# First full version of a pre-LayerNorm masked graph-attention layer in raw Bass: split-fp16 matmuls, DMA transposes and a per-engine loop over pairs of query tiles

A Trainium2 kernel in raw Bass, reviewed for correctness before it was run.

## The reference

~~~python
import numpy as np
import jax
import jax.numpy as jnp
def _softmax(x, axis=-1):
    return jax.nn.softmax(x, axis=axis)
def _gelu(x):
    return jax.nn.gelu(x, approximate=True)
def _silu(x):
    return jax.nn.silu(x)
def _sigmoid(x):
    return jax.nn.sigmoid(x)
def _layernorm(x, axis=-1, eps=1e-05):
    m = jnp.mean(x, axis=axis, keepdims=True)
    v = jnp.var(x, axis=axis, keepdims=True)
    return (x - m) / jnp.sqrt(v + eps)
def _scatter_add(tgt, idx, src, axis=0):
    return tgt.at[idx].add(src)
def _segment_sum(src, seg, n):
    return jax.ops.segment_sum(src, seg, n)
kernel_name = 'mk_adj_preln_d1_adj_r2_fc8ceb'
def setup_inputs(seed: int=0):
    np.random.seed(seed)
    _w = jnp.asarray
    def _rec_inputs():
        import jax
        import jax.numpy as jnp
        _gk = jax.random.key(seed)
        x = -0.0002928 + 1 * jax.random.normal(jax.random.fold_in(_gk, 1), (4096, 256), jnp.float32)
        _a = jax.random.bernoulli(jax.random.fold_in(_gk, 2), 0.00390625, (4096, 4096))
        adj = _a
        return (x, adj)
    x, adj = _rec_inputs()
    def _L0_gnn_setup():
        import jax, jax.numpy as jnp
        import numpy as np
        N = 4096
        D = 256
        NEG = -1e+30
        key = jax.random.key(seed)
        ks = jax.random.split(key, 5)
        neuron_states = jax.random.normal(ks[0], (N, D), dtype=jnp.float32)
        adjacency = jax.random.bernoulli(ks[1], 0.05, (N, N))
        Wq = jax.random.normal(ks[2], (D, D), dtype=jnp.float32) / np.sqrt(D)
        Wk = jax.random.normal(ks[3], (D, D), dtype=jnp.float32) / np.sqrt(D)
        Wv = jax.random.normal(ks[4], (D, D), dtype=jnp.float32) / np.sqrt(D)
        return {'neuron_states': neuron_states, 'adjacency': adjacency, 'Wq': Wq, 'Wk': Wk, 'Wv': Wv}
    _L0_gnn_all = _L0_gnn_setup()
    _L0_gnn_in = {k: v for k, v in _L0_gnn_all.items() if k in ('Wq', 'Wk', 'Wv')}
    del _L0_gnn_all
    return {'x': x, 'adj': adj, 'L0_gnn_Wq': _L0_gnn_in['Wq'], 'L0_gnn_Wk': _L0_gnn_in['Wk'], 'L0_gnn_Wv': _L0_gnn_in['Wv']}
def reference(x, adj, L0_gnn_Wq, L0_gnn_Wk, L0_gnn_Wv):
    import jax
    import jax.numpy as jnp
    def _L0_gnn_ref(neuron_states, adjacency, Wq, Wk, Wv):
        import jax, jax.numpy as jnp
        import numpy as np
        N = 4096
        D = 256
        NEG = -1e+30
        q = neuron_states @ Wq.T
        k = neuron_states @ Wk.T
        v = neuron_states @ Wv.T
        mask = adjacency.T
        scores = jnp.where(mask, q @ k.T, NEG)
        attn = jax.nn.softmax(scores, axis=1)
        attn = jnp.where(mask, attn, 0.0)
        return attn @ v
    h = jnp.maximum(_layernorm(x, axis=-1), 0.0)
    x = x + _L0_gnn_ref(h, adj, L0_gnn_Wq, L0_gnn_Wk, L0_gnn_Wv)
    return x
_drawn_inputs = setup_inputs
def setup_inputs(seed=0):
    import zlib
    import numpy as np
    out = dict(_drawn_inputs(seed))
    spreads = {}
    factors = {}
    for name, (base, spread) in spreads.items():
        noise = np.random.default_rng([zlib.crc32(name.encode()), seed]).standard_normal(out[name].shape)
        drawn = base * np.exp(spread * noise) if base else spread * noise
        out[name] = jnp.asarray(drawn.astype(out[name].dtype))
    for name, factor in factors.items():
        out[name] = (out[name] * factor).astype(out[name].dtype)
    return out
~~~

## The kernel

A first version; none has passed the check yet.

The kernel normalises x, applies ReLU, and keeps the transposed result on chip as an fp16 high and low part. Scores then come from h (WqᵀWk) hᵀ with nearly fp32 accuracy. Each trip handles 256 query rows as two interleaved tiles: the adjacency is transposed as 16-bit words, so the two bytes of a word mask the two tiles, and the exponentials are split and transposed by DMA before they weigh v. All five engines run their own loop over pairs, with the weighting of one pair overlapping the scores of the next, ordered by counting semaphores.

~~~python
import math
from contextlib import ExitStack
import concourse.bass as bass
from concourse import mybir
ALU = mybir.AluOpType
ACT = mybir.ActivationFunctionType
AX_X = mybir.AxisListType.X
F32 = mybir.dt.float32
F16 = mybir.dt.float16
BF16 = mybir.dt.bfloat16
U8 = mybir.dt.uint8
U16 = mybir.dt.uint16
P = 128
LN_EPS = 1e-5
MASKED = 1e30
NO_EDGE_MAX = -1e29
OPERAND_SCALE = 1024.0
SQUARES_FLOOR = 1e-30
LOG_P_SCALE = 14 * math.log(2.0)
def attention_layer(nc, x, adj, Wq, Wk, Wv, out):
    N, D = x.shape
    KC = D // P
    TILES = N // P
    PAIRS = TILES // 2
    SEG = 1024
    NSEG = N // SEG
    BANK = 512
    HALF = N // 2
    HC = HALF // P
    GROUP = 4
    GROUPS = TILES // GROUP
    assert KC == 2 and NSEG == 4 and GROUP * P == BANK
    adj_words = adj.bitcast(U16)
    x_chunks = x.rearrange("(c p) d -> p c d", p=P)
    x_pairs = x.rearrange("(b p two) d -> b p (two d)", p=P, two=2)
    out_pairs = out.rearrange("(b p two) d -> b p (two d)", p=P, two=2)
    with ExitStack() as ctx:
        def sb(name, shape, dt):
            return ctx.enter_context(nc.sbuf_tensor(name, shape, dt))
        def ps(name, shape):
            return ctx.enter_context(nc.psum_tensor(name, shape, F32))
        def sem(name):
            return ctx.enter_context(nc.semaphore(name))
        hT_hi = sb("hT_hi", [P, KC, N], F16)
        hT_lo = sb("hT_lo", [P, KC, N], F16)
        v_hilo = sb("v_hilo", [P, TILES, 2, D], F16)
        gT_hi = sb("gT_hi", [P, KC, 2 * P], F16)
        gT_lo = sb("gT_lo", [P, KC, 2 * P], F16)
        score = sb("score", [P, 2, N], F32)
        x_in = score[:, :, :].rearrange("p t (c d) -> p (t c) d", d=D)
        p_hi = sb("p_hi", [P, N], F16)
        p_lo = sb("p_lo", [P, N], F16)
        pT_hi = sb("pT_hi", [P, 2, TILES, P], F16)
        pT_lo = sb("pT_lo", [P, 2, TILES, P], F16)
        edge_words = sb("edge_words", [P, 1, N], U16)
        edge_bytes = edge_words[:, 0, :].bitcast(U8).rearrange("p (n two) -> p two n", two=2)
        edge_bias = sb("edge_bias", [P, 2, N], BF16)
        wq = sb("wq", [P, KC, D], F32)
        wk = sb("wk", [P, KC, D], F32)
        wv = sb("wv", [P, KC, D], F32)
        a_f = sb("a_f", [P, KC * D], F32)
        a_hi = sb("a_hi", [P, KC, D], F16)
        a_lo = sb("a_lo", [P, KC, D], F16)
        wvT_hi = sb("wvT_hi", [P, KC, D], F16)
        wvT_lo = sb("wvT_lo", [P, KC, D], F16)
        squares = sb("squares", [P, KC * D], F32)
        ident = sb("ident", [P, P], F32)
        ones = sb("ones", [P, P], F32)
        norm_diag = sb("norm_diag", [P, KC, P], F32)
        v_scale_row = sb("v_scale_row", [P, D], F32)
        sumsq = sb("sumsq", [P, 3], F32)
        norm = sb("norm", [P, 3], F32)
        inv_norm = sb("inv_norm", [P, 3], F32)
        score_scale = sb("score_scale", [P, 1], F32)
        stats = sb("stats", [P, TILES, 6], F32)
        mean_var = sb("mean_var", [P, TILES, 2], F32)
        var_eps = sb("var_eps", [P, TILES], F32)
        std = sb("std", [P, TILES], F32)
        rstd0 = sb("rstd0", [P, TILES], F32)
        newton = sb("newton", [P, TILES], F32)
        rstd = sb("rstd", [P, TILES], F32)
        seg_max = sb("seg_max", [P, NSEG], F32)
        row_max = sb("row_max", [P, 1], F32)
        neg_max = sb("neg_max", [P, 1], F32)
        exp_bias = sb("exp_bias", [P, 2], F32)
        half_sum = sb("half_sum", [P, 2, 2], F32)
        row_sum = sb("row_sum", [P, 1], F32)
        inv_sum = sb("inv_sum", [P, 2], F32)
        sum_hi = sb("sum_hi", [P, D], F32)
        sum_lo = sb("sum_lo", [P, D], F32)
        attn = sb("attn", [P, D], F32)
        x_res = sb("x_res", [P, 2 * D], F32)
        y = sb("y", [P, 2 * D], F32)
        seg_ps = [ps(f"seg_ps{i}", [P, SEG]) for i in range(2)]
        acc_ps = ps("acc_ps", [P, 2 * D])
        g_ps = ps("g_ps", [P, KC * 2 * P])
        w_ps = ps("w_ps", [P, KC * D])
        aux_ps = ps("aux_ps", [P, BANK])
        x_loaded = [sem(f"x_loaded{g}") for g in range(GROUPS)]
        weights_loaded = sem("weights_loaded")
        edges_loaded = sem("edges_loaded")
        x_res_loaded = sem("x_res_loaded")
        hi_transposed = [sem(f"hi_transposed{c}") for c in range(2)]
        lo_transposed = [sem(f"lo_transposed{c}") for c in range(2)]
        y_stored = sem("y_stored")
        zeroed = sem("zeroed")
        consts_ready = sem("consts_ready")
        product_ready = sem("product_ready")
        squares_ready = sem("squares_ready")
        total_ready = sem("total_ready")
        norms_ready = sem("norms_ready")
        wv_scaled = sem("wv_scaled")
        wvT_ready = sem("wvT_ready")
        wvT_hi_ready = sem("wvT_hi_ready")
        weights_split = sem("weights_split")
        a_hi_ready = sem("a_hi_ready")
        var_ready = sem("var_ready")
        std_ready = sem("std_ready")
        xn_ready = sem("xn_ready")
        xT_ready = sem("xT_ready")
        hT_hi_ready = sem("hT_hi_ready")
        hT_ready = sem("hT_ready")
        v_ps_ready = sem("v_ps_ready")
        v_hi_ready = sem("v_hi_ready")
        v_ready = sem("v_ready")
        g_ps_ready = sem("g_ps_ready")
        g_hi_ready = sem("g_hi_ready")
        g_ready = sem("g_ready")
        bias_ready = sem("bias_ready")
        scores_ready = sem("scores_ready")
        scores_masked = sem("scores_masked")
        max_ready = sem("max_ready")
        exp_ready = sem("exp_ready")
        hi_ready = sem("hi_ready")
        lo_ready = sem("lo_ready")
        weighted = sem("weighted")
        sums_ready = sem("sums_ready")
        attn_ready = sem("attn_ready")
        y_ready = sem("y_ready")
        dve_step = sem("dve_step")
        block = ctx.enter_context(nc.Block())
        @block.sync
        def _(sp):
            def load_x(g):
                sp.dma_start(x_in[:, g * GROUP:(g + 1) * GROUP, :],
                             x_chunks[:, g * GROUP:(g + 1) * GROUP, :]).then_inc(x_loaded[g], 16)
            load_x(0)
            load_x(1)
            for w_sb, w in ((wq, Wq), (wk, Wk), (wv, Wv)):
                sp.dma_start(w_sb[:, :, :], w.rearrange("(c p) d -> p c d", p=P)).then_inc(weights_loaded, 16)
            for g in range(2, GROUPS):
                load_x(g)
            def load_edges(b):
                sp.dma_start_transpose(edge_words[:, :, :],
                                       adj_words[:, bass.ds(b * P, P)]).then_inc(edges_loaded, 16)
            def transpose_parts(n, t, reused):
                if reused:
                    sp.wait_ge(weighted, n - 1)
                for part, partT, ready, done in ((p_hi, pT_hi, hi_ready, hi_transposed),
                                                 (p_lo, pT_lo, lo_ready, lo_transposed)):
                    for c in range(2):
                        sp.wait_ge(ready, 2 * n + c + 1)
                        sp.dma_start_transpose(partT[:, t, c * HC:(c + 1) * HC, :],
                                               part[:, c * HALF:(c + 1) * HALF]).then_inc(done[c], 16)
            def load_residual(b):
                sp.wait_ge(y_ready, 2 * b)
                sp.dma_start(x_res[:, :], x_pairs[bass.ds(b, 1), :, :].rearrange("b p d -> (b p) d")
                             ).then_inc(x_res_loaded, 16)
            def store(b):
                sp.wait_ge(y_ready, 2 * b + 2)
                sp.dma_start(out_pairs[bass.ds(b, 1), :, :].rearrange("b p d -> (b p) d"), y[:, :]
                             ).then_inc(y_stored, 16)
            def pair(b, first=False, last=False):
                if not last:
                    sp.wait_ge(bias_ready, 2 * b + 2)
                    load_edges(b + 1)
                if not first:
                    load_residual(b - 1)
                for t in range(2):
                    transpose_parts(2 * b + t, t, reused=not first)
                if not first:
                    store(b - 1)
            load_edges(0)
            pair(0, first=True)
            with sp.Fori(1, PAIRS - 1) as b:
                pair(b)
            pair(PAIRS - 1, last=True)
            load_residual(PAIRS - 1)
            store(PAIRS - 1)
            sp.wait_ge(y_stored, 16 * PAIRS)
        @block.gpsimd
        def _(pool):
            pool.memset(ident[:, :], 0.0).then_inc(zeroed, 1)
            pool.memset(ones[:, :], 1.0)
            pool.wait_ge(zeroed, 1)
            pool.affine_select(out=ident[:, :], in_=ident[:, :], compare_op=ALU.not_equal, fill=1.0,
                               base=0, pattern=[[-1, P]], channel_multiplier=1).then_inc(consts_ready, 1)
            def edge_bias_of(n, t, b, reused):
                pool.wait_ge(edges_loaded, 16 * b + 16)
                if reused:
                    pool.wait_ge(scores_masked, NSEG * (n - 1))
                pool.tensor_scalar(edge_bias[:, t, :], edge_bytes[:, t, :], -1.0, MASKED,
                                   ALU.add, ALU.mult).then_inc(bias_ready, 1)
            def finish(n, t, b):
                pool.wait_ge(sums_ready, n + 1)
                pool.tensor_tensor(attn[:, :], sum_hi[:, :], sum_lo[:, :], ALU.add).then_inc(attn_ready, 1)
                pool.wait_ge(attn_ready, n + 1)
                if t == 0:
                    pool.wait_ge(x_res_loaded, 16 * b + 16)
                    pool.wait_ge(y_stored, 16 * b)
                pool.tensor_tensor(y[:, t * D:(t + 1) * D], attn[:, :], x_res[:, t * D:(t + 1) * D],
                                   ALU.add).then_inc(y_ready, 1)
            def pair(b, first=False, last=False):
                for t in range(2):
                    if not first:
                        finish(2 * (b - 1) + t, t, b - 1)
                    if not last:
                        edge_bias_of(2 * (b + 1) + t, t, b + 1, reused=True)
            for t in range(2):
                edge_bias_of(t, t, 0, reused=False)
            pair(0, first=True)
            with pool.Fori(1, PAIRS - 1) as b:
                pair(b)
            pair(PAIRS - 1, last=True)
            for t in range(2):
                finish(2 * (PAIRS - 1) + t, t, PAIRS - 1)
        @block.scalar
        def _(act):
            def group_std(g):
                act.wait_ge(var_ready, g + 1)
                cols = slice(g * GROUP, (g + 1) * GROUP)
                act.activation(std[:, cols], var_eps[:, cols], ACT.Sqrt).then_inc(std_ready, 1)
            def group_hT_hi(g):
                act.wait_ge(xT_ready, g + 1)
                for k in range(KC):
                    last = act.activation(hT_hi[:, k, g * BANK:(g + 1) * BANK],
                                          seg_ps[g % 2][:, k * BANK:(k + 1) * BANK], ACT.Relu)
                last.then_inc(hT_hi_ready, 1)
            act.wait_ge(weights_loaded, 48)
            for k in range(KC):
                last = act.activation(squares[:, k * D:(k + 1) * D], wv[:, k, :], ACT.Square,
                                      accum_out=sumsq[:, 1 + k:2 + k])
            last.then_inc(squares_ready, 1)
            act.wait_ge(product_ready, 1)
            act.wait_ge(squares_ready, 1)
            act.activation(squares[:, :], w_ps[:, :], ACT.Square,
                           accum_out=sumsq[:, 0:1]).then_inc(squares_ready, 1)
            act.wait_ge(total_ready, 1)
            act.activation(norm[:, :], inv_norm[:, :], ACT.Sqrt).then_inc(norms_ready, 1)
            act.wait_ge(total_ready, 2)
            act.activation(a_hi[:, :, :].rearrange("p k d -> p (k d)"), a_f[:, :], ACT.Copy).then_inc(a_hi_ready, 1)
            act.wait_ge(wvT_ready, 1)
            act.activation(wvT_hi[:, :, :].rearrange("p k d -> p (k d)"), w_ps[:, :], ACT.Copy).then_inc(wvT_hi_ready, 1)
            for g in range(GROUPS + 1):
                if g < GROUPS:
                    group_std(g)
                if g >= 1:
                    group_hT_hi(g - 1)
            def split_g_hi(b):
                act.wait_ge(g_ps_ready, b + 1)
                if not (isinstance(b, int) and b == 0):
                    act.wait_ge(scores_ready, 2 * NSEG * b)
                act.activation(gT_hi[:, :, :].rearrange("p k d -> p (k d)"), g_ps[:, :], ACT.Copy
                               ).then_inc(g_hi_ready, 1)
            def softmax(n, t, reused):
                act.wait_ge(max_ready, n + 1)
                for c in range(2):
                    half = score[:, t, c * HALF:(c + 1) * HALF]
                    act.activation(half, half, ACT.Exp, bias=exp_bias[:, t:t + 1], scale=score_scale[:, 0:1],
                                   accum_out=half_sum[:, t, c:c + 1]).then_inc(exp_ready, 1)
                for c in range(2):
                    act.wait_ge(exp_ready, 2 * n + c + 1)
                    if reused:
                        act.wait_ge(hi_transposed[c], 16 * n)
                    act.activation(p_hi[:, c * HALF:(c + 1) * HALF], score[:, t, c * HALF:(c + 1) * HALF],
                                   ACT.Copy).then_inc(hi_ready, 1)
            def v_hi_of(g):
                act.wait_ge(v_ps_ready, g + 1)
                act.activation(v_hilo[:, g * GROUP:(g + 1) * GROUP, 0, :],
                               seg_ps[g % 2][:, :].rearrange("p (c d) -> p c d", d=D), ACT.Copy
                               ).then_inc(v_hi_ready, 1)
            def pair(b, first=False, last=False):
                softmax(2 * b, 0, reused=True)
                softmax(2 * b + 1, 1, reused=True)
                if first:
                    for g in range(GROUPS):
                        v_hi_of(g)
                if not last:
                    split_g_hi(b + 1)
            split_g_hi(0)
            pair(0, first=True)
            with act.Fori(1, PAIRS - 1) as b:
                pair(b)
            pair(PAIRS - 1, last=True)
        @block.vector
        def _(dve):
            steps = [0]
            def step(instruction):
                instruction.then_inc(dve_step, 1)
                steps[0] = steps[0] + 1
                dve.wait_ge(dve_step, steps[0])
            def group_stats(g):
                dve.wait_ge(x_loaded[g], 16)
                for c in range(g * GROUP, (g + 1) * GROUP):
                    last = dve.bn_stats(stats[:, c, :], x_in[:, c, :])
                step(last)
                for c in range(g * GROUP, (g + 1) * GROUP):
                    last = dve.bn_aggr(mean_var[:, c, :], stats[:, c, :])
                step(last)
                dve.tensor_scalar(var_eps[:, g * GROUP:(g + 1) * GROUP],
                                  mean_var[:, g * GROUP:(g + 1) * GROUP, 1], LN_EPS, None,
                                  ALU.add).then_inc(var_ready, 1)
            def group_normalise(g):
                cols = slice(g * GROUP, (g + 1) * GROUP)
                dve.wait_ge(std_ready, g + 1)
                step(dve.reciprocal(rstd0[:, cols], std[:, cols]))
                step(dve.tensor_tensor(newton[:, cols], rstd0[:, cols], rstd0[:, cols], ALU.mult))
                step(dve.tensor_tensor(newton[:, cols], newton[:, cols], var_eps[:, cols], ALU.mult))
                step(dve.tensor_scalar(newton[:, cols], newton[:, cols], -0.5, 1.5, ALU.mult, ALU.add))
                step(dve.tensor_tensor(rstd[:, cols], newton[:, cols], rstd0[:, cols], ALU.mult))
                for c in range(g * GROUP, (g + 1) * GROUP):
                    last = dve.tensor_scalar(x_in[:, c, :], x_in[:, c, :], mean_var[:, c, 0:1],
                                             rstd[:, c:c + 1], ALU.subtract, ALU.mult)
                last.then_inc(xn_ready, 1)
            def group_hT_lo(g):
                dve.wait_ge(hT_hi_ready, g + 1)
                for k in range(KC):
                    cols = slice(g * BANK, (g + 1) * BANK)
                    last = dve.scalar_tensor_tensor(hT_lo[:, k, cols], seg_ps[g % 2][:, k * BANK:(k + 1) * BANK],
                                                    0.0, hT_hi[:, k, cols], ALU.max, ALU.subtract)
                last.then_inc(hT_ready, 1)
            def split_weights():
                dve.wait_ge(squares_ready, 2)
                dve.wait_ge(product_ready, 2)
                dve.tensor_scalar(inv_norm[:, 0:1], aux_ps[:, 0:1], SQUARES_FLOOR, None, ALU.max)
                dve.tensor_scalar(inv_norm[:, 1:3], sumsq[:, 1:3], SQUARES_FLOOR, None,
                                  ALU.max).then_inc(total_ready, 1)
                dve.wait_ge(norms_ready, 1)
                step(dve.reciprocal(inv_norm[:, :], norm[:, :]))
                dve.tensor_scalar(a_f[:, :], w_ps[:, :], inv_norm[:, 0:1], OPERAND_SCALE,
                                  ALU.mult, ALU.mult).then_inc(total_ready, 1)
                dve.tensor_scalar(score_scale[:, :], norm[:, 0:1], 1.0 / OPERAND_SCALE, None, ALU.mult)
                for k in range(KC):
                    dve.tensor_scalar(wv[:, k, :], wv[:, k, :], inv_norm[:, 1 + k:2 + k], OPERAND_SCALE,
                                      ALU.mult, ALU.mult)
                    last = dve.tensor_scalar(norm_diag[:, k, :], ident[:, :], norm[:, 1 + k:2 + k],
                                             1.0 / OPERAND_SCALE, ALU.mult, ALU.mult)
                last.then_inc(wv_scaled, 1)
                dve.wait_ge(a_hi_ready, 1)
                dve.tensor_tensor(a_lo[:, :, :].rearrange("p k d -> p (k d)"), a_f[:, :],
                                  a_hi[:, :, :].rearrange("p k d -> p (k d)"), ALU.subtract)
                dve.wait_ge(wvT_hi_ready, 1)
                dve.tensor_tensor(wvT_lo[:, :, :].rearrange("p k d -> p (k d)"), w_ps[:, :],
                                  wvT_hi[:, :, :].rearrange("p k d -> p (k d)"), ALU.subtract)
                dve.wait_ge(product_ready, 3)
                dve.tensor_copy(v_scale_row[:, :], aux_ps[:, 0:D]).then_inc(weights_split, 1)
            dve.wait_ge(consts_ready, 1)
            split_weights()
            for g in range(GROUPS + 2):
                if g < GROUPS:
                    group_stats(g)
                if 1 <= g <= GROUPS:
                    group_normalise(g - 1)
                if g >= 2:
                    group_hT_lo(g - 2)
            def split_g_lo(b):
                dve.wait_ge(g_hi_ready, b + 1)
                dve.tensor_tensor(gT_lo[:, :, :].rearrange("p k d -> p (k d)"), g_ps[:, :],
                                  gT_hi[:, :, :].rearrange("p k d -> p (k d)"), ALU.subtract).then_inc(g_ready, 1)
            def mask_and_max(n, t):
                dve.wait_ge(bias_ready, n + 1)
                for s in range(NSEG):
                    cols = slice(s * SEG, (s + 1) * SEG)
                    dve.wait_ge(scores_ready, NSEG * n + s + 1)
                    dve.tensor_tensor_reduce(out=score[:, t, cols], in0=seg_ps[s % 2][:, :],
                                             in1=edge_bias[:, t, cols], scale=1.0, scalar=-3e38,
                                             op0=ALU.add, op1=ALU.max,
                                             accum_out=seg_max[:, s:s + 1]).then_inc(scores_masked, 1)
                dve.wait_ge(scores_masked, NSEG * (n + 1))
                step(dve.reduce_max(row_max[:, :], seg_max[:, :], AX_X))
                step(dve.tensor_scalar(neg_max[:, :], row_max[:, :], NO_EDGE_MAX, -1.0, ALU.max, ALU.mult))
                dve.tensor_scalar(exp_bias[:, t:t + 1], neg_max[:, :], score_scale[:, 0:1], LOG_P_SCALE,
                                  ALU.mult, ALU.add).then_inc(max_ready, 1)
            def split_p_lo(n, t):
                for c in range(2):
                    half = slice(c * HALF, (c + 1) * HALF)
                    dve.wait_ge(hi_ready, 2 * n + c + 1)
                    dve.wait_ge(lo_transposed[c], 16 * n)
                    dve.tensor_tensor(p_lo[:, half], score[:, t, half], p_hi[:, half],
                                      ALU.subtract).then_inc(lo_ready, 1)
            def scale_sums(n, t):
                dve.wait_ge(weighted, n + 1)
                dve.wait_ge(attn_ready, n)
                for part, cols in ((sum_hi, slice(0, D)), (sum_lo, slice(D, 2 * D))):
                    last = dve.scalar_tensor_tensor(part[:, :], acc_ps[:, cols], inv_sum[:, t:t + 1],
                                                    v_scale_row[:, :], ALU.mult, ALU.mult)
                last.then_inc(sums_ready, 1)
            def invert_sum(t):
                step(dve.tensor_tensor(row_sum[:, :], half_sum[:, t, 0:1], half_sum[:, t, 1:2], ALU.add))
                step(dve.tensor_scalar(row_sum[:, :], row_sum[:, :], 1.0, None, ALU.max))
                step(dve.reciprocal(inv_sum[:, t:t + 1], row_sum[:, :]))
            def v_lo_of(g):
                dve.wait_ge(v_hi_ready, g + 1)
                dve.tensor_tensor(v_hilo[:, g * GROUP:(g + 1) * GROUP, 1, :],
                                  seg_ps[g % 2][:, :].rearrange("p (c d) -> p c d", d=D),
                                  v_hilo[:, g * GROUP:(g + 1) * GROUP, 0, :], ALU.subtract).then_inc(v_ready, 1)
            def pair(b, first=False, last=False):
                for t in range(2):
                    n = 2 * b + t
                    mask_and_max(n, t)
                    split_p_lo(n, t)
                    if t == 1 and first:
                        for g in range(GROUPS):
                            v_lo_of(g)
                    if t == 1 and not last:
                        split_g_lo(b + 1)
                    if not first:
                        scale_sums(n - 2, t)
                    invert_sum(t)
            PAIR_STEPS = 2 * 5
            split_g_lo(0)
            pair(0, first=True)
            base = steps[0]
            with dve.Fori(1, PAIRS - 1) as b:
                steps[0] = base + (b - 1) * PAIR_STEPS
                pair(b)
            steps[0] = base + (PAIRS - 2) * PAIR_STEPS
            pair(PAIRS - 1, last=True)
            for t in range(2):
                scale_sums(2 * (PAIRS - 1) + t, t)
        @block.tensor
        def _(pe):
            pe.wait_ge(weights_loaded, 48)
            for m in range(KC):
                for k in range(KC):
                    last = pe.matmul(w_ps[:, m * D:(m + 1) * D], wq[:, k, m * P:(m + 1) * P], wk[:, k, :],
                                     start=(k == 0), stop=(k == KC - 1))
            last.then_inc(product_ready, 1)
            pe.wait_ge(consts_ready, 1)
            pe.wait_ge(squares_ready, 2)
            pe.matmul(aux_ps[:, 0:1], ones[:, :], sumsq[:, 0:1], start=True, stop=True).then_inc(product_ready, 1)
            pe.wait_ge(wv_scaled, 1)
            pe.wait_ge(a_hi_ready, 1)
            for k in range(KC):
                for m in range(KC):
                    last = pe.transpose(w_ps[:, m * D + k * P:m * D + (k + 1) * P],
                                        wv[:, k, m * P:(m + 1) * P], ident[:, :])
            last.then_inc(wvT_ready, 1)
            for k in range(KC):
                last = pe.matmul(aux_ps[:, k * P:(k + 1) * P], ones[:, :], norm_diag[:, k, :],
                                 start=True, stop=True)
            last.then_inc(product_ready, 1)
            for g in range(GROUPS):
                pe.wait_ge(xn_ready, g + 1)
                if g >= 2:
                    pe.wait_ge(hT_ready, g - 1)
                for c in range(GROUP):
                    for k in range(KC):
                        last = pe.transpose(seg_ps[g % 2][:, k * BANK + c * P:k * BANK + (c + 1) * P],
                                            x_in[:, g * GROUP + c, k * P:(k + 1) * P], ident[:, :])
                last.then_inc(xT_ready, 1)
            def project_g(b):
                passes = [(a, h, k) for a, h in ((a_hi, hT_hi), (a_hi, hT_lo), (a_lo, hT_hi)) for k in range(KC)]
                for m in range(KC):
                    for i, (a, h, k) in enumerate(passes):
                        last = pe.matmul(g_ps[:, m * 2 * P:(m + 1) * 2 * P], a[:, k, m * P:(m + 1) * P],
                                         h[:, k, bass.ds(b * 2 * P, 2 * P)],
                                         start=(i == 0), stop=(i == len(passes) - 1))
                last.then_inc(g_ps_ready, 1)
            def scores(n, t, reused):
                passes = [(g, h, k) for g, h in ((gT_hi, hT_hi), (gT_hi, hT_lo), (gT_lo, hT_hi)) for k in range(KC)]
                for s in range(NSEG):
                    if reused or s >= 2:
                        pe.wait_ge(scores_masked, NSEG * n + s - 1)
                    for i, (g, h, k) in enumerate(passes):
                        for j in range(SEG // BANK):
                            key = s * SEG + j * BANK
                            last = pe.matmul(seg_ps[s % 2][:, j * BANK:(j + 1) * BANK], g[:, k, t:2 * P:2],
                                             h[:, k, key:key + BANK], start=(i == 0), stop=(i == len(passes) - 1))
                    last.then_inc(scores_ready, 1)
            def project_v(g):
                pe.wait_ge(v_ready, g - 1) if g >= 2 else pe.wait_ge(scores_masked, 2 * NSEG)
                passes = [(h, w, k) for h, w in ((hT_hi, wvT_hi), (hT_hi, wvT_lo), (hT_lo, wvT_hi)) for k in range(KC)]
                for c in range(GROUP):
                    chunk = g * GROUP + c
                    for i, (h, w, k) in enumerate(passes):
                        last = pe.matmul(seg_ps[g % 2][:, c * D:(c + 1) * D], h[:, k, chunk * P:(chunk + 1) * P],
                                         w[:, k, :], start=(i == 0), stop=(i == len(passes) - 1))
                last.then_inc(v_ps_ready, 1)
            def weigh(n, t):
                pe.wait_ge(sums_ready, n)
                for half in range(2):
                    pe.wait_ge(hi_transposed[half], 16 * n + 16)
                    for c in range(half * HC, (half + 1) * HC):
                        pe.matmul(acc_ps[:, :], pT_hi[:, t, c, :], v_hilo[:, c, :, :].rearrange("p h d -> p (h d)"),
                                  start=(c == 0), stop=False)
                for half in range(2):
                    pe.wait_ge(lo_transposed[half], 16 * n + 16)
                    for c in range(half * HC, (half + 1) * HC):
                        last = pe.matmul(acc_ps[:, 0:D], pT_lo[:, t, c, :], v_hilo[:, c, 0, :],
                                         start=False, stop=(c == TILES - 1))
                last.then_inc(weighted, 1)
            def pair(b, first=False, last=False):
                pe.wait_ge(g_ready, b + 1)
                scores(2 * b, 0, reused=not first)
                if not first:
                    weigh(2 * b - 2, 0)
                scores(2 * b + 1, 1, reused=True)
                if not last:
                    project_g(b + 1)
                if first:
                    for g in range(GROUPS):
                        project_v(g)
                    pe.wait_ge(v_ready, GROUPS)
                else:
                    weigh(2 * b - 1, 1)
            pe.wait_ge(weights_split, 1)
            pe.wait_ge(hT_ready, GROUPS)
            project_g(0)
            pair(0, first=True)
            with pe.Fori(1, PAIRS - 1) as b:
                pair(b)
            pair(PAIRS - 1, last=True)
            for t in range(2):
                weigh(2 * (PAIRS - 1) + t, t)
def kernel(x, adj, L0_gnn_Wq, L0_gnn_Wk, L0_gnn_Wv):
    import numpy as np
    import concourse.bacc as bacc
    from concourse.bass_utils import run_bass_kernel_spmd
    nc = bacc.Bacc("TRN2", target_bir_lowering=False, num_devices=1)
    arrays, args = {}, []
    for name, a in (("x", x), ("adj", adj), ("Wq", L0_gnn_Wq), ("Wk", L0_gnn_Wk), ("Wv", L0_gnn_Wv)):
        a = np.ascontiguousarray(a)
        arrays[f"in_{name}"] = a
        args.append(nc.dram_tensor(f"in_{name}", a.shape, mybir.dt.from_np(a.dtype), kind="ExternalInput").ap())
    out = nc.dram_tensor("out", arrays["in_x"].shape, F32, kind="ExternalOutput").ap()
    attention_layer(nc, *args, out)
    r = run_bass_kernel_spmd(nc, [arrays], core_ids=[0])
    return r.results[0]["out"]
~~~

## The check

The check is the build for the chip, then a run in the instruction-level simulator with its race detector on. The run must end, and the outputs must be finite and agree with the reference within bounds. The ways it can end:

A. it passes
B. a data race: two accesses to the same memory (SBUF, PSUM or DRAM) that nothing orders, a PSUM bank conflict among them
C. a semaphore race: a wait that different increments can meet, or an increment or clear that is not ordered with a wait and can change what the wait sees
D. deadlock or hang: instructions wait on each other for ever, whether the build finds the cycle, the simulator stops, or the run times out
E. NaN or inf turns up in an output or on the way
F. wrong values: finite, but they differ from the reference by more than the check allows
G. a read of memory that was never written or still holds another tile's data, or an access out of bounds
H. the build refuses the kernel: no space, an operand or instruction that the hardware rules do not allow, or a check of the builder such as low-precision accumulation
I. the chip stops the program with an error

## The review, before the run

**Space.** PSUM: two `seg_ps` of 2 banks plus `acc_ps`, `g_ps`, `w_ps` and `aux_ps` make exactly 8 banks. SBUF comes to about 196 KiB per partition. The Trainium skill's SBUF page gives about 208 KiB usable, so it fits. There are 51 semaphores.

**Layout.** Query column `t:2 * P:2` is row 256b+2p+t. That matches byte t of word 128b+p, and `x_pairs`. `wvT`, `v_scale_row` and the `pT` chunks index consistently.

**Prologue.**
- `x_in` aliases `score`. The first masked write waits on `scores_ready`, which follows every PE transpose.
- `w_ps` is reused only after `a_hi_ready`, so both ACT's square and DVE's `a_f` have read it.
- The transpose of group g into `seg_ps[g % 2]` waits `hT_ready` ≥ g-1, which covers group g-2. ACT reads before DVE through `hT_hi_ready`, so no two engines share a bank.

**Score ring.** `pe.wait_ge(scores_masked, NSEG * n + s - 1)`: for n=1, s=0 it is 3, the third segment of tile 0, which last held `seg_ps[0]`. `project_v` starts at 8, and pair 1 starts after `v_ready` 8.

**Main-loop buffers.**
- `edge_bias[t]`: rewritten at `scores_masked` ≥ 4(n-1), so tile n-2 is done. `edge_words` is reloaded after `bias_ready` 2b+2.
- `p_hi`: ACT waits `hi_transposed[c]` ≥ 16n. DVE's read of it precedes the next `max_ready`.
- `p_lo`: DVE waits `lo_transposed[c]` ≥ 16n.
- `pT[t]`: SP waits `weighted` ≥ n-1, so weigh(n-2) is done.
- `gT`: ACT waits `scores_ready` ≥ 8b. `g_ps` is protected by `g_ready` b+1.
- `acc_ps`: weigh(n) waits `sums_ready` ≥ n. `sum_hi` and `sum_lo` wait `attn_ready` ≥ n.
- `x_res` waits `y_ready` 2b. `y` waits `y_stored` 16b.
- `inv_sum[t]`: `scale_sums(n - 2, t)` runs before `invert_sum(t)` replaces it.

**DMA semaphores.** The repeated ones have one transfer in flight: each next transfer depends on a consumer that waited for the previous full count. `weights_loaded` waits for all 48.

**Deadlock.** In trip b, SP's tile 2b needs weigh(2b-2), which follows only scores(2b). SP's `store(b - 1)` needs weigh(2b-1) and DVE's `scale_sums(2b-1)`. Neither needs a later SP instruction. Pool's wait for edges b+1 is met by the load at the start of the same SP trip. Loop trips are 1 to 14. The tail waits for 32 `y_ready` and 256 `y_stored`. `PAIR_STEPS` is 2·(2+3)=10, as counted.

**Same-engine reads after writes.** DVE uses `step`; ACT waits `exp_ready`; Pool waits `attn_ready`; `seg_max` has its own `scores_masked` wait.

**Numerics.** `p` peaks at 2^14, inside fp16. Masked scores give exp 0, and a row without edges gets `row_sum` 1 and output 0. `a` is about 4, `v` about 700, `g` about 45. Only lo·lo products are dropped.

**Least trusted.**
1. `attn` on Pool: the `y` addition of tile n reads it and the addition of tile n+1 overwrites it, with only program order between. Both touch the same partitions. The skill's GPSIMD page describes the hazard between Q7 cores as one across different cores' partitions, so this order should hold unless the detector is stricter.
2. `acc_ps[:, D:2D]` never sees `stop=True`, since the stopping matmul covers only `0:D`. The PSUM page says the stop flag has no effect on the chip, and the start clears the whole bank. A simulator check on open groups might object.
3. Builder acceptance: a bool adjacency passed through `from_np` and `bitcast(U16)`, and `dma_start_transpose` with a register offset and a three-dimensional destination.

No line traced gives a wrong count or an unordered cross-engine pair.

Chances: A 52%, B 15%, C 3%, D 4%, E 2%, F 5%, G 4%, H 13%, I 2%.

Forecast: A.

## The result

The version failed with a data race.

~~~text
RaceCondition: Single-core race (core 0)
WRITE(attn) without proper synchronization with prior op READ(attn) which is Pool instruction #14, but this WRITE is only synchronized with Pool instructions through #13.
Prior Instruction I-214 :  PL TensorTensor wait:S[y_stored]>=R[Pool_tmp_208] out=[dt.float32@y_set:[[512, 128], [1, 256]]] in=[dt.float32@attn_set:[[256, 128], [1, 256]], dt.float32@x_res_set:[[512, 128], [1, 256]]] op=AluOpType.add  update:S[y_ready]++1
Current Instruction I-233 :  PL TensorTensor wait:S[sums_ready]>=R[Pool_tmp_230] out=[dt.float32@attn_set:[[256, 128], [1, 256]]] in=[dt.float32@sum_hi_set:[[256, 128], [1, 256]], dt.float32@sum_lo_set:[[256, 128], [1, 256]]] op=AluOpType.add  update:S[attn_ready]++1
~~~

## The repair

A later version passed the same check. Against the failing version:

~~~diff
--- before.py
+++ after.py
@@ -138,6 +138,9 @@
         attn_ready = sem("attn_ready")
         y_ready = sem("y_ready")
         dve_step = sem("dve_step")
+        def wait_alone(engine, semaphore, value):
+            engine.wait_ge(semaphore, value)
+            engine.nop(nofuse=True)
         block = ctx.enter_context(nc.Block())
         @block.sync
         def _(sp):
@@ -159,7 +162,7 @@
                 for part, partT, ready, done in ((p_hi, pT_hi, hi_ready, hi_transposed),
                                                  (p_lo, pT_lo, lo_ready, lo_transposed)):
                     for c in range(2):
-                        sp.wait_ge(ready, 2 * n + c + 1)
+                        wait_alone(sp, ready, 2 * n + c + 1)
                         sp.dma_start_transpose(partT[:, t, c * HC:(c + 1) * HC, :],
                                                part[:, c * HALF:(c + 1) * HALF]).then_inc(done[c], 16)
             def load_residual(b):
@@ -172,7 +175,7 @@
                              ).then_inc(y_stored, 16)
             def pair(b, first=False, last=False):
                 if not last:
-                    sp.wait_ge(bias_ready, 2 * b + 2)
+                    wait_alone(sp, bias_ready, 2 * b + 2)
                     load_edges(b + 1)
                 if not first:
                     load_residual(b - 1)
@@ -196,12 +199,13 @@
             pool.affine_select(out=ident[:, :], in_=ident[:, :], compare_op=ALU.not_equal, fill=1.0,
                                base=0, pattern=[[-1, P]], channel_multiplier=1).then_inc(consts_ready, 1)
             def edge_bias_of(n, t, b, reused):
-                pool.wait_ge(edges_loaded, 16 * b + 16)
                 if reused:
                     pool.wait_ge(scores_masked, NSEG * (n - 1))
+                wait_alone(pool, edges_loaded, 16 * b + 16)
                 pool.tensor_scalar(edge_bias[:, t, :], edge_bytes[:, t, :], -1.0, MASKED,
                                    ALU.add, ALU.mult).then_inc(bias_ready, 1)
             def finish(n, t, b):
+                pool.wait_ge(y_ready, n)
                 pool.wait_ge(sums_ready, n + 1)
                 pool.tensor_tensor(attn[:, :], sum_hi[:, :], sum_lo[:, :], ALU.add).then_inc(attn_ready, 1)
                 pool.wait_ge(attn_ready, n + 1)
@@ -371,7 +375,7 @@
                 dve.wait_ge(bias_ready, n + 1)
                 for s in range(NSEG):
                     cols = slice(s * SEG, (s + 1) * SEG)
-                    dve.wait_ge(scores_ready, NSEG * n + s + 1)
+                    wait_alone(dve, scores_ready, NSEG * n + s + 1)
                     dve.tensor_tensor_reduce(out=score[:, t, cols], in0=seg_ps[s % 2][:, :],
                                              in1=edge_bias[:, t, cols], scale=1.0, scalar=-3e38,
                                              op0=ALU.add, op1=ALU.max,
~~~

## Which parts matter

Each of these was run through the same check:

- only the part of the repair at lines 141 to 141 (from `block = ctx.enter_context(nc.Block())`) of the failing version: failed with a data race, as before
- only the part of the repair at lines 205 to 205 (from `pool.wait_ge(sums_ready, n + 1)`) of the failing version: passed the check

## Why

The fault is in Pool's `finish`. It writes the single buffer `attn` with `pool.tensor_tensor(attn[:, :], sum_hi[:, :], sum_lo[:, :], ALU.add)` and increments `attn_ready`. It then reads `attn` in the addition into `y` and increments `y_ready`. The next call of `finish` writes `attn` again. Its only wait before that write is `pool.wait_ge(sums_ready, n + 1)`.

Call the two tiles n and n+1 and follow that wait back:
- The write for tile n+1 waits for `sums_ready` ≥ n+2.
- The increment that brings it there comes from DVE's `scale_sums` of tile n+1, whose `dve.wait_ge(attn_ready, n)` is, for that tile, a wait for n+1.
- The increment that brings `attn_ready` to n+1 belongs to Pool's first addition for tile n.

The chain therefore proves that the writer of `attn` for tile n has completed. Pool's own `pool.wait_ge(attn_ready, n + 1)` proves the same and no more. The reader is the next Pool addition, and it announces itself only through `y_ready`. Nothing on the path to the later write waits for that count. SP waits for `y_ready`, but only for the residual load and the store.

This is the message. The prior READ(attn) is the `y` addition, Pool #14. The WRITE is ordered only after Pool instructions through #13, which fits the `attn` addition just before it.

The position can be read from the operands. I-214 carries `S[y_stored]>=R[Pool_tmp_208]`. The `y_stored` wait exists only under `if t == 0:`, and a register value points to the loop body. The next write of `attn` in code order is the one for `t` = 1 of the same trip, which is I-233. The instruction between them, `edge_bias_of`, increments `bias_ready`. DVE's wait for the tile in hand needs only a count reached a pair earlier, so it gives no order either.

The other boundary is from `t` = 1 of one trip to `t` = 0 of the next. It has no wait on the earlier `y` addition in `finish` either. No run shows that boundary by itself.

The line of the repair that removes the fault is `pool.wait_ge(y_ready, n)` at the head of `finish`. `y_ready` rises once per tile, and only by the `y` addition, so the value n means that tiles 0 to n-1 have all been read out of `attn`. For tile 0 the wait is for 0 and passes at once. It cannot deadlock, because the addition it waits for stands earlier in Pool's own order. The run with only this part passed the check. It is a real ordering of the two accesses, in the form the kernel already uses for the read after the write.

The rest is not needed for this check. That covers `wait_alone` with its `engine.nop(nofuse=True)`, its uses on SP, Pool and DVE, and the changed order of waits in `edge_bias_of`. The helper's definition alone failed as before, as it must, since nothing calls it. The uses of `wait_alone` were not run alone, but the one-line run passed without them.

The evidence does not settle which trip or tile the detector stopped at, because the message does not say how it numbers Pool's instructions. Nor does it settle what the `wait_alone` lines are for.

## On a chip

Probably only the checker objects, though no chip run is shown. The Trainium skill's GPSIMD page says that each core serves its own 16 partitions and starts the next instruction once its share of the last is done, and it puts the stale-data hazard on partitions of a different core. Here both additions use all 128 partitions in the same way, so each core overwrites only the part of `attn` that it has itself read; the page does not state or measure this write-after-read case.

## The review in hindsight

The review named the exact place and chose another letter. Its first least-trusted item says that the `y` addition of tile n reads `attn` and the next addition overwrites it, "with only program order between". It then closed the doubt with "so this order should hold unless the detector is stricter".

That step argued from how the chip's cores behave. The check is a race detector; the review left open whether it accepts program order on Pool, and its forecast assumed that it does.

The kernel gave a hint. It does not rely on program order for Pool's own reads after writes: it waits `zeroed` between memset and `affine_select`, and `attn_ready` between the two additions over the same partitions. The review listed the second of these under "Same-engine reads after writes" and made no matching list of writes after reads on the same engine. Its closing line speaks of "a wrong count or an unordered cross-engine pair" and not of a pair on one engine.

Tracing `sums_ready` back to `attn_ready` would have shown that the chain ends one instruction short of the reader.

The other two doubts, the column half of `acc_ps` without a stop flag and the builder's acceptance of the transposes and casts, were rightly not chosen. The one-line repair passed with both unchanged.

## What to carry to other kernels

For each buffer that one engine writes, reads and writes again, look for a wait on the reader's completion before the second write, also when all three are on the same engine. Trace the wait back to the instruction that increments it: a chain that ends at the buffer's earlier writer does not cover the reader that follows. This detector did not accept program order on Pool for a write after a read, even with identical partitions, and one wait on the reader's own semaphore was enough to pass.
